# A change to a kernel

A Trainium2 kernel in Tile for eight cores. Each change is traced through the code before it is run; then its result is given, and at the end why.

## The inputs

From the reference program:

~~~python
kernel_name = 'mk_flamingo_gated_d2_seqx_r4_bf2016'
~~~

The reference program's inputs, by name, type and shape, before any split over the cores:

~~~text
x: bfloat16 [16, 256, 256]
ctx_1024: bfloat16 [16, 77, 256]
mask_BxSxS2_ff0: bfloat16 [16, 256, 77]
g_xattn: bfloat16 [2]
g_ffn: bfloat16 [2]
L0_xattn_w_q: bfloat16 [256, 256]
L0_xattn_b_q: bfloat16 [256]
L0_xattn_w_kv: bfloat16 [256, 512]
L0_xattn_b_kv: bfloat16 [512]
L0_xattn_w_out: bfloat16 [256, 256]
L0_xattn_b_out: bfloat16 [256]
L0_ffn_w1: bfloat16 [8, 256, 1024]
L0_ffn_b1: bfloat16 [8, 1024]
L0_ffn_w2: bfloat16 [8, 1024, 256]
L0_ffn_b2: bfloat16 [8, 256]
L0_ffn_wr: bfloat16 [256, 8]
L0_ffn_br: bfloat16 [8]
L1_xattn_wq_kernel: bfloat16 [256, 256]
L1_xattn_wq_bias: bfloat16 [256]
L1_xattn_wk_kernel: bfloat16 [256, 256]
L1_xattn_wk_bias: bfloat16 [256]
L1_xattn_wv_kernel: bfloat16 [256, 256]
L1_xattn_wv_bias: bfloat16 [256]
L1_ffn_Wg: bfloat16 [256, 8]
L1_ffn_bg: bfloat16 [8]
L1_ffn_W1: bfloat16 [8, 256, 256]
L1_ffn_b1: bfloat16 [8, 256]
L1_ffn_W2: bfloat16 [8, 256, 256]
L1_ffn_b2: bfloat16 [8, 256]
~~~

## The kernel

This version passes the check below.

~~~python
import numpy as np
import concourse.bass as bass
import concourse.tile as tile
from concourse import mybir
from concourse.libnrt import PhysicalAddress, get_dma_mask_from_physical, logical_to_physical_core_id
F32 = mybir.dt.float32
BF = mybir.dt.bfloat16
F16 = mybir.dt.float16
I32 = mybir.dt.int32
U32 = mybir.dt.uint32
AF = mybir.ActivationFunctionType
OP = mybir.AluOpType
AX = mybir.AxisListType
ET = mybir.EngineType
ALL = ("core_a", "core_b", "hbm")
Z = 77
E = 8
def input_shard_spec():
    return {
        "x": (ALL, None, None),
        "ctx_1024": (ALL, None, None),
        "mask_BxSxS2_ff0": (ALL, None, None),
    }
def _bf(a):
    import ml_dtypes
    return np.ascontiguousarray(a).astype(ml_dtypes.bfloat16)
def _consts():
    p = np.arange(128)
    ident = np.eye(128)
    ones = np.ones((128, 128))
    tri = (p[:, None] < p[None, :]).astype(np.float64)
    onerow = np.zeros((128, 128))
    onerow[0] = 1
    hm0 = np.zeros((128, 6))
    for c in range(96):
        hm0[c, c // 16] = 1
    big = -1e12
    m_sz = np.where(np.arange(Z)[None, :] >= p[:, None], big, 0.0)
    m_zs = np.zeros((128, 128))
    m_zs[:Z] = np.where(np.arange(Z)[:, None] >= p[None, :], big, 0.0)
    parts = (("ident", ident), ("orow", np.tile(onerow, (1, 2))), ("m_sz", m_sz), ("_", np.zeros((128, 1))), ("m_zs", m_zs), ("ones", ones), ("tri", tri))
    cb = np.concatenate([v for _, v in parts], axis=1)
    off = {}
    o = 0
    for nme, v in parts:
        off[nme] = (o, v.shape[1])
        o += v.shape[1]
    kr = np.zeros((2, 16, 3, 6, 2, Z))
    for h in range(16):
        kr[0, h, h // 6, h % 6] = 1
    for h in range(8):
        kr[1, h, h // 3, h % 3] = 1
    cf = np.zeros((128, 16), np.float32)
    cf[:, 0:8] = np.arange(8)[None, :]
    for c in range(4):
        cf[:, 8 + c] = p + 128 * c
    hmx = np.repeat(hm0[:96], 2 * Z, axis=1)
    return _bf(cb), off, _bf(kr), cf, np.tile(np.arange(512, dtype=np.float16)[None, :], (128, 1)), _bf(hmx)
def kernel(tc, ins, outs, dbg=None):
    nc = tc.nc
    cb_np, cof, kr_np, cf_np, io_np, hmx_np = _consts()
    d_cb = nc.inline_tensor(cb_np, name="c_cb")
    d_kr = nc.inline_tensor(kr_np, name="c_kr")
    d_cf = nc.inline_tensor(cf_np, name="c_cf")
    d_io = nc.inline_tensor(io_np, name="c_io")
    d_hmx = nc.inline_tensor(hmx_np, name="c_hmx")
    out = outs[0]
    with tc.sbuf_pool(name="cst", bufs=1) as cst, tc.sbuf_pool(name="wk", bufs=1) as wk, tc.psum_pool(name="ps", bufs=1) as ps:
        def big(shape=(128, 1024), dt=F32):
            return ps.tile(list(shape), dt, name="big", tag="big", bufs=2)
        def sm(shape=(128, 512), dt=F32):
            return ps.tile(list(shape), dt, name="sm", tag="sm", bufs=2)
        def acc(shape=(128, 512), dt=F32):
            return ps.tile(list(shape), dt, name="acc", tag="acc", bufs=2)
        RB1, RB2 = 0, 64
        rr = "(k p) f -> p k f"
        x = cst.tile([128, 4, 256], BF, name="x")
        nhalf = cst.tile([128, 2], F32, name="nhalf")
        rw = cst.tile([128, 4 * 288 + 3 * 256 + 16], BF, name="rw")
        wz = cst.tile([128, 128], BF, name="wz")
        nc.vector.memset(wz[:], 1.0)
        nc.vector.memset(rw[:, 0:576], 0.0)
        nc.vector.memset(nhalf[:], -0.5)
        xv = ins["x"][:, :, :].rearrange("b (t p) f -> p (b t) f", p=128)
        cb = cst.tile([128, cb_np.shape[1]], BF, name="cb")
        ctx = cst.tile([Z, 2, 256], BF, name="ctx")
        nc.sync.dma_start(out=x[:, 0:2, :], in_=xv[:, 0:2, :])
        nc.scalar.dma_start(out=cb[:, 0:384], in_=d_cb[:, 0:384])
        nc.sync.dma_start(out=ctx[:], in_=ins["ctx_1024"][:, :, :].rearrange("b z f -> z b f"))
        wt = cst.tile([128, 2], F32, name="wt")
        wqp = [cst.tile([128, 2, 288], BF, name=f"wqp{i}") for i in range(2)]
        wkp = [cst.tile([128, 2, 288], BF, name=f"wkp{i}") for i in range(2)]
        wv = [cst.tile([128, 2, 256], BF, name=f"wv{i}") for i in range(2)]
        rows = cst.tile([128, 128], BF, name="rows")
        bqk = [rw[:, j * 288:(j + 1) * 288] for j in range(4)]
        bvb = [rw[:, 1152 + j * 256:1408 + j * 256] for j in range(2)]
        bo = rw[:, 1664:1920]
        brt = [rw[:, 1920 + j * 8:1928 + j * 8] for j in range(2)]
        for i in range(2):
            nc.vector.memset(wqp[i][:, :, 256:288], 0.0)
            nc.vector.memset(wkp[i][:, :, 256:288], 0.0)
        nc.vector.memset(rw[:, 576:1936], 0.0)
        nc.vector.memset(rows[:], 0.0)
        nc.gpsimd.dma_start(out=wkp[0][:, :, 0:256], in_=ins["L0_xattn_w_kv"][:, 0:256].rearrange(rr, p=128))
        def brow(eng, ap, dst):
            eng.dma_start(out=dst[0:1, 0:256], in_=ap.unsqueeze(0))
        brow(nc.scalar, ins["L0_xattn_b_kv"][0:256], bqk[1])
        nc.scalar.dma_start(out=wqp[0][:, :, 0:256], in_=ins["L0_xattn_w_q"][:, :].rearrange(rr, p=128))
        nc.sync.dma_start(out=x[:, 2:4, :], in_=xv[:, 2:4, :])
        hmx = cst.tile([96, 6, 2 * Z], BF, name="hmx")
        nc.sync.dma_start(out=hmx[:], in_=d_hmx[:, :].rearrange("p (j z) -> p j z", j=6))
        tc.keep_in_program_order(nc.scalar.activation(wt[:, 0:1], nhalf[:, 0:1], AF.Exp))
        brow(nc.sync, ins["L0_xattn_b_q"][:], bqk[0])
        nc.gpsimd.dma_start(out=wv[0][:], in_=ins["L0_xattn_w_kv"][:, 256:512].rearrange(rr, p=128))
        kbd = [cst.tile([112, 3, 6 if i == 0 else 3, 2, Z], BF, name=f"kbd{i}") for i in range(2)]
        nc.sync.dma_start(out=kbd[0][96:112], in_=d_kr[0])
        nc.sync.dma_start(out=cb[:, 384:], in_=d_cb[:, 384:])
        brow(nc.sync, ins["L0_xattn_b_kv"][256:512], bvb[0])
        msk = cst.tile([128, 4, Z], BF, name="msk")
        gg = cst.tile([128, 4], BF, name="gg")
        nc.sync.dma_start(out=gg[:, 0:2], in_=ins["g_xattn"][:].partition_broadcast(128))
        nc.sync.dma_start(out=gg[:, 2:4], in_=ins["g_ffn"][:].partition_broadcast(128))
        wout = cst.tile([128, 2, 256], BF, name="wout")
        nc.sync.dma_start(out=wout[:], in_=ins["L0_xattn_w_out"][:, :].rearrange(rr, p=128))
        brow(nc.sync, ins["L0_xattn_b_out"][:], bo)
        nc.sync.dma_start(out=wkp[1][:, :, 0:256], in_=ins["L1_xattn_wk_kernel"][:, :].rearrange(rr, p=128))
        nc.sync.dma_start(out=wv[1][:], in_=ins["L1_xattn_wv_kernel"][:, :].rearrange(rr, p=128))
        brow(nc.sync, ins["L1_xattn_wk_bias"][:], bqk[3])
        brow(nc.sync, ins["L1_xattn_wv_bias"][:], bvb[1])
        nc.sync.dma_start(out=msk[:], in_=ins["mask_BxSxS2_ff0"][:, :, :].rearrange("b (t p) z -> p (b t) z", p=128))
        cf = cst.tile([128, 16], F32, name="cf")
        nc.sync.dma_start(out=cf[:], in_=d_cf[:, :])
        def c(name):
            o, w = cof[name]
            return cb[:, o:o + w]
        ident = c("ident")
        w1 = [cst.tile([128, 2, 1024], BF, name=f"w1_{e}", tag=f"wa{e}") for e in range(E)]
        w2 = [cst.tile([128, 8, 256], BF, name=f"w2_{e}") for e in range(E)]
        wrt = [cst.tile([128, 2, 8], BF, name=f"wrt{i}") for i in range(2)]
        io = cst.tile([128, 512], F16, name="io")
        v1 = cst.tile([128, E, 2, 256], BF, name="v1")
        v2 = cst.tile([128, E, 2, 256], BF, name="v2")
        b2w = cst.tile([128, 256], BF, name="b2w")
        selT = cst.tile([128, 4, 128], BF, name="selT")
        yE_all = cst.tile([128, 4, 2, 512], BF, name="yE")
        yE4 = [yE_all[:, e] for e in range(4)]
        yE = yE4 + yE4
        xE4 = [cst.tile([128, 2, 512], BF, name=f"xE{e}") for e in range(4)]
        xE = xE4 + xE4
        xs = cst.tile([128, 2, 1024], BF, name="xs")
        ys = cst.tile([128, 2, 1024], BF, name="ys")
        def late_loads():
            nc.sync.dma_start(out=rows[RB1:RB1 + 64, :], in_=ins["L0_ffn_b1"][:, :].rearrange("e (i c) -> (e i) c", c=128))
            nc.sync.dma_start(out=rows[80:96, :], in_=ins["L1_ffn_b1"][:, :].rearrange("e (i c) -> (e i) c", c=128))
            nc.sync.dma_start(out=rows[RB2:RB2 + 16, :], in_=ins["L0_ffn_b2"][:, :].rearrange("e (i c) -> (e i) c", c=128))
            brow(nc.sync, ins["L1_xattn_wq_bias"][:], bqk[2])
            nc.sync.dma_start(out=wrt[0][:], in_=ins["L0_ffn_wr"][:, :].rearrange(rr, p=128))
            nc.sync.dma_start(out=brt[0][0:1, :], in_=ins["L0_ffn_br"][:].unsqueeze(0))
            nc.sync.dma_start(out=io[:], in_=d_io[:, :])
            nc.sync.dma_start(out=wqp[1][:, :, 0:256], in_=ins["L1_xattn_wq_kernel"][:, :].rearrange(rr, p=128))
            nc.sync.dma_start(out=kbd[1][96:112], in_=d_kr[1, :, :, 0:3])
            for e in range(E):
                nc.sync.dma_start(out=w1[e][:], in_=ins["L0_ffn_w1"][e].rearrange(rr, p=128))
                nc.sync.dma_start(out=w2[e][:], in_=ins["L0_ffn_w2"][e].rearrange(rr, p=128))
            nc.sync.dma_start(out=wrt[1][:], in_=ins["L1_ffn_Wg"][:, :].rearrange(rr, p=128))
            nc.sync.dma_start(out=brt[1][0:1, :], in_=ins["L1_ffn_bg"][:].unsqueeze(0))
            nc.sync.dma_start(out=v1[:], in_=ins["L1_ffn_W1"][:, :, :].rearrange("e (k p) f -> p e k f", p=128))
            nc.sync.dma_start(out=v2[:], in_=ins["L1_ffn_W2"][:, :, :].rearrange("e (k p) f -> p e k f", p=128))
        def late_fills(after):
            for buf, w in ((yE_all[:].rearrange("p e k n -> p (e k n)"), 4096), (xs[:, 0, 512:1024], 512), (xs[:, 1, 512:1024], 512), (b2w[:], 256)):
                n = w // 256
                v = buf.rearrange("p (n w) -> p n w", n=n)
                nc.gpsimd.tensor_copy(v[:, :, 0:1], after.unsqueeze(1).broadcast_to([128, n, 1]))
                for j in range(n):
                    nc.gpsimd.memset(v[:, j, :], 0.0)
            nc.sync.dma_start(out=b2w[0:8, :], in_=ins["L1_ffn_b2"][:, :])
        tg = cst.tile([128, 4], F32, name="tg")
        nc.gpsimd.memset(kbd[1][0:96].rearrange("p g j b z -> p (g j b z)"), 0.0)
        bTb = cst.tile([128, 64], F32, name="bTb")
        def bias_cols2():
            pT = sm([128, 128])
            nc.tensor.matmul(pT[:, 0:96], lhsT=rows[:], rhs=ident[:, 0:96], start=True, stop=True)
            nc.vector.tensor_copy(bTb[:, 0:16], pT[:, 64:80])
            nc.vector.tensor_copy(bTb[:, 48:64], pT[:, 80:96])
            nc.vector.tensor_copy(bTb[:, 16:48].rearrange("p (a c) -> p a c", c=2), pT[:, 0:64].rearrange("p (a c) -> p a c", c=4)[:, :, 2:4])
        def warm(n, rhs, lhs=None):
            pw = acc()
            for _ in range(n):
                nc.tensor.matmul(pw[:, 0:rhs.shape[1]], lhsT=ident if lhs is None else lhs, rhs=rhs, start=True, stop=True, skip_group_check=True)
        def warm_table(fn, src):
            nc.scalar.activation(wt[0:src.shape[0], 0:1], src, fn)
        inv = float(1.0 / np.sqrt(32.0))
        ctxT = cst.tile([128, 2, 2, Z], BF, name="ctxT")
        warm(24, wz[:], wz[:])
        for b in range(2):
            p = sm([128, 2, 128], BF)
            for k in range(2):
                nc.tensor.transpose(p[:, k, 0:Z], ctx[:, b, k * 128:(k + 1) * 128], ident[0:Z, 0:Z])
            nc.scalar.activation(ctxT[:, :, b, :], p[:, :, 0:Z], AF.Identity)
        va = [cst.tile([Z, 2, 16 if i == 0 else 8, 17 if i == 0 else 33], BF, name=f"va{i}") for i in range(2)]
        def prep_k(i, pool, kts):
            d = 16 if i == 0 else 32
            hg = 96 // d
            for g in range(3):
                if i == 0 or g == 0:
                    pp = (sm if i == 0 and g == 2 else pool)()
                p = pp[:, 0:2 * Z] if i == 0 else pp[:, g * 2 * Z:(g + 1) * 2 * Z]
                for k in range(2):
                    nc.tensor.matmul(p[0:96, :], lhsT=wkp[i][:, k, g * 96:(g + 1) * 96], rhs=ctxT[:, k, :, :].rearrange("p b z -> p (b z)"), start=k == 0, stop=False)
                nc.tensor.matmul(p[0:96, :], lhsT=bqk[2 * i + 1][:, g * 96:(g + 1) * 96], rhs=c("orow")[:, 0:2 * Z], start=False, stop=True)
                nh = min(hg, 256 // d - g * hg)
                if i == 0:
                    kt = wk.tile([96, 2 * Z], BF, name="kt", bufs=3)
                    nc.scalar.activation(kt[:], p[0:96, :], AF.Identity)
                    kts.append((kt, nh))
                    yield
            if i == 1:
                for g in range(3):
                    for j in range(min(hg, 8 - g * hg)):
                        nc.scalar.activation(kbd[i][32 * j:32 * j + 32, g, j].rearrange("p b z -> p (b z)"), pp[32 * j:32 * j + 32, g * 2 * Z:(g + 1) * 2 * Z], AF.Identity)
                yield
        def split_k(eng, kts, g):
            kt, nh = kts[g]
            eng.tensor_tensor(
                out=kbd[0][0:96, g, 0:nh].rearrange("p j b z -> p j (b z)"),
                in0=kt[:].unsqueeze(1).broadcast_to([96, nh, 2 * Z]), in1=hmx[:, 0:nh, :], op=OP.mult)
        def prep_v(i, pool):
            d = 16 if i == 0 else 32
            nc.gpsimd.memset(va[i][:, :, :, d:d + 1], 1.0)
            p = pool()
            for b in range(2):
                o = p[0:Z, b * 256:(b + 1) * 256]
                for k in range(2):
                    nc.tensor.matmul(o, lhsT=ctxT[:, k, b, :], rhs=wv[i][:, k, :], start=k == 0, stop=False, skip_group_check=True)
                nc.tensor.matmul(o, lhsT=c("orow")[:, 0:Z], rhs=bvb[i], start=False, stop=True, skip_group_check=True)
            nc.scalar.activation(va[i][:, :, :, 0:d], p[0:Z, 0:512].rearrange("z (b h d) -> z b h d", b=2, d=d), AF.Identity, scale=1.0 if i == 0 else tg[0:Z, 1:2])
        def ln_stats(xin, b):
            mv = wk.tile([128, 2, 2], F32, name="mv", bufs=3)
            sts = [wk.tile([128, 6], F32, name="st", bufs=4) for _ in range(2)]
            for t in range(2):
                nc.vector.bn_stats(sts[t][:], xin[:, 2 * b + t, :])
            for t in range(2):
                nc.vector.bn_aggr(mv[:, t, :], sts[t][:])
            rs = wk.tile([128, 2], F32, name="rs", bufs=3)
            ve = wk.tile([128, 2], F32, name="ve", bufs=3)
            nc.vector.tensor_scalar(ve[:].unsqueeze(2), mv[:, :, 1:2], 1e-5, None, OP.add)
            nc.gpsimd.tensor_tensor(rs[:], ve[:], nhalf[:], OP.pow)
            return mv, rs
        def ln_norm(xin, b, xn, o, mv, rs):
            for t in range(2):
                nc.vector.tensor_scalar(xn[:, o + t, :], xin[:, 2 * b + t, :], mv[:, t, 0:1], rs[:, t:t + 1], OP.subtract, OP.mult)
        def ln_out(xn, xnT, o, dve, pool=None):
            p = (pool or sm)([128, 2, 256], BF)
            for t in range(2):
                for k in range(2):
                    nc.tensor.transpose(p[:, k, t * 128:(t + 1) * 128], xn[:, o + t, k * 128:(k + 1) * 128], ident)
            if dve:
                nc.vector.tensor_copy(xnT[:, :, o * 128:o * 128 + 256], p[:])
            else:
                nc.scalar.activation(xnT[:, :, o * 128:o * 128 + 256], p[:], AF.Identity)
        lastp = {}
        def attention(i, xin, xout, b):
            H = 16 if i == 0 else 8
            d = 256 // H
            hg = 96 // d
            xn = wk.tile([128, 2, 256], BF, name="xa", bufs=2)
            xnT = wk.tile([128, 2, 256], BF, name="xaT", bufs=2)
            mv, rs = ln_stats(xin, b)
            yield "S"
            ln_norm(xin, b, xn, 0, mv, rs)
            yield "N"
            ln_out(xn, xnT, 0, b == 1 and i == 0, big if i == 0 else sm)
            yield "T"
            qa = wk.tile([112, 3, 256], BF, name="qa", bufs=2)
            for g in range(3):
                p = acc() if g == 2 else sm()
                for k in range(2):
                    nc.tensor.matmul(p[0:96, 0:256], lhsT=wqp[i][:, k, g * 96:(g + 1) * 96], rhs=xnT[:, k, :], start=k == 0, stop=False)
                nc.tensor.matmul(p[0:96, 0:256], lhsT=bqk[2 * i][:, g * 96:(g + 1) * 96], rhs=c("orow"), start=False, stop=True)
                nc.scalar.activation(qa[0:96, g, :], p[0:96, 0:256], AF.Identity, scale=1.0 if i == 0 else inv)
                if g < 2:
                    yield f"q{g}"
            yield "Q"
            nm = wk.tile([128, 2, 112], BF, name="nm", bufs=2)
            nc.gpsimd.memset(nm[:], 0.0)
            def scores(o, g, nh, tt):
                masked = i == 1 or tt == 0
                nc.tensor.matmul(o, lhsT=qa[0:96, g, tt * 128:(tt + 1) * 128], rhs=kbd[i][0:96, g, 0:nh, b, :], start=True, stop=not masked)
                if masked:
                    m = c("m_sz") if i == 0 else msk1[:, 2 * b + tt, :]
                    nc.tensor.matmul(o, lhsT=ident, rhs=m.unsqueeze(1).broadcast_to([128, nh, Z]), start=False, stop=True)
            n2 = H - 2 * hg
            if b == 0:
                for tt in range(2):
                    p = big((128, 2, 512))
                    for g in range(2):
                        scores(p[:, g, 0:hg * Z].rearrange("p (j z) -> p j z", z=Z), g, hg, tt)
                    nc.vector.tensor_reduce(nm[:, tt, 96:96 + 2 * hg].rearrange("p (g j) -> p g j", g=2), p[:, :, 0:hg * Z].rearrange("p g (j z) -> p g j z", z=Z), AX.X, OP.max, negate=True)
                yield "C"
                p = big((128, 2, 512))
                for tt in range(2):
                    scores(p[:, tt, 0:n2 * Z].rearrange("p (j z) -> p j z", z=Z), 2, n2, tt)
                nc.vector.tensor_reduce(nm[:, :, 96 + 2 * hg:96 + H], p[:, :, 0:n2 * Z].rearrange("p t (j z) -> p t j z", z=Z), AX.X, OP.max, negate=True)
            else:
                for tt in range(2):
                    for g in range(3):
                        nh = min(hg, H - g * hg)
                        if tt or g:
                            yield f"C{3 * tt + g}"
                        p = acc()
                        o = p[:, 0:nh * Z].rearrange("p (j z) -> p j z", z=Z)
                        scores(o, g, nh, tt)
                        nc.vector.tensor_reduce(nm[:, tt, 96 + g * hg:96 + g * hg + nh], o, AX.X, OP.max, negate=True)
            yield "D"
            p = sm([128, 256], BF)
            for tt in range(2):
                nc.tensor.transpose(p[0:112, tt * 128:(tt + 1) * 128], nm[:, tt, :], ident)
            nmx = p[96:112, :].unsqueeze(1).broadcast_to([16, 3, 256])
            if b == 0:
                nc.scalar.activation(qa[96:112, :, :], nmx, AF.Identity)
            else:
                nc.vector.tensor_copy(qa[96:112, :, :], nmx)
            yield "M"
            pt = wk.tile([Z, H, 256], BF, name="pt", tag="pt", bufs=2)
            for h0 in range(0, H, 4):
                if h0:
                    yield f"E{h0 // 4}"
                p = big()
                for j in range(4):
                    g, jj = divmod(h0 + j, hg)
                    o = p[0:Z, j * 256:(j + 1) * 256]
                    nc.tensor.matmul(o, lhsT=kbd[i][0:112, g, jj, b, :], rhs=qa[0:112, g, :], start=True, stop=False, skip_group_check=True)
                    if i == 0:
                        nc.tensor.matmul(o[:, 0:Z], lhsT=ident[0:Z, 0:Z], rhs=c("m_zs")[0:Z, 0:Z], start=False, stop=True, skip_group_check=True)
                    else:
                        nc.tensor.matmul(o, lhsT=ident[0:Z, 0:Z], rhs=mskT[:, b, :], start=False, stop=True, skip_group_check=True)
                nc.scalar.activation(pt[:, h0:h0 + 4, :].rearrange("z h s -> z (h s)"), p[0:Z, :], AF.Exp)
            lastp[i] = pt
            yield f"E{H // 4}"
            ao = wk.tile([128, 2, 256], BF, name="ao", bufs=2)
            pvs = []
            def weigh(tt):
                p = acc()
                pv = p[:, 0:H * (d + 1)].rearrange("p (h e) -> p h e", e=d + 1)
                for h in range(H):
                    nc.tensor.matmul(pv[:, h, :], lhsT=pt[:, h, tt * 128:(tt + 1) * 128], rhs=va[i][:, b, h, :], start=True, stop=True, skip_group_check=True)
                pvs.append(pv)
            def scale(tt):
                pv, t = pvs[tt], 2 * b + tt
                rc = wk.tile([128, 16], F32, name="rc", bufs=2)
                nc.vector.reciprocal(rc[:, 0:H].unsqueeze(2), pv[:, :, d:d + 1])
                if i == 0:
                    nc.vector.tensor_tensor(ao[:, tt, :].rearrange("p (h d) -> p h d", d=d), pv[:, :, 0:d], rc[:, 0:H].unsqueeze(2).broadcast_to([128, H, d]), OP.mult)
                else:
                    af = wk.tile([128, 256], F32, name="af", bufs=2)
                    nc.vector.tensor_tensor(af[:].rearrange("p (h d) -> p h d", d=d), pv[:, :, 0:d], rc[:, 0:H].unsqueeze(2).broadcast_to([128, H, d]), OP.mult)
                    nc.gpsimd.tensor_tensor(xout[:, t, :], af[:], xin[:, t, :], OP.add)
            weigh(0)
            yield "V0"
            if b == 0:
                scale(0)
                yield "W0"
            weigh(1)
            yield "V1"
            if b == 1:
                scale(0)
                yield "W0"
            scale(1)
            yield "W1"
            if i == 0:
                pp = sm([128, 2, 2, 128], BF)
                for tt in range(2):
                    for k in range(2):
                        nc.tensor.transpose(pp[:, tt, k, :], ao[:, tt, k * 128:(k + 1) * 128], ident)
                aoT = wk.tile([128, 2, 2, 128], BF, name="aoT", bufs=2)
                nc.vector.tensor_copy(aoT[:], pp[:])
                po = sm([128, 2, 256])
                for tt in range(2):
                    nc.tensor.matmul(po[:, tt, :], lhsT=c("orow")[:, 0:128], rhs=bo, start=tt == 0, stop=False, skip_group_check=True)
                yield "P"
                for tt in range(2):
                    for k in range(2):
                        nc.tensor.matmul(po[:, tt, :], lhsT=aoT[:, tt, k, :], rhs=wout[:, k, :], start=False, stop=k == 1, skip_group_check=True)
                yield "G"
                sl = slice(2 * b, 2 * b + 2)
                nc.vector.scalar_tensor_tensor(out=xout[:, sl, :], in0=po[:], scalar=tg[:, 0:1], in1=xin[:, sl, :], op0=OP.mult, op1=OP.add)
            yield "F"
        def route(i, b, xnT, m8, ix, o):
            pl = sm([128, 2, 8])
            for t in range(2):
                u = o + t
                for k in range(2):
                    nc.tensor.matmul(pl[:, t, :], lhsT=xnT[:, k, u * 128:(u + 1) * 128], rhs=wrt[i][:, k, :], start=k == 0, stop=False)
                nc.tensor.matmul(pl[:, t, :], lhsT=c("orow")[:, 0:128], rhs=brt[i], start=False, stop=True)
            for t in range(2):
                nc.vector.max(m8[:, 2 * b + t, :], pl[:, t, :])
                nc.vector.max_index(ix[:, 2 * b + t, :], m8[:, 2 * b + t, :], pl[:, t, :])
        def moe1(xin, xout, b):
            xn = wk.tile([128, 2, 256], BF, name="xa", bufs=2)
            xnT = wk.tile([128, 2, 256], BF, name="xaT", bufs=2)
            mv, rs = ln_stats(xin, b)
            yield "S"
            ln_norm(xin, b, xn, 0, mv, rs)
            yield "N"
            ln_out(xn, xnT, 0, b == 1)
            yield "T"
            m8 = wk.tile([128, 4, 8], F32, name="m8", bufs=2)
            ix = wk.tile([128, 4, 8], U32, name="ix", bufs=2)
            route(1, b, xnT, m8, ix, 0)
            sl = slice(2 * b, 2 * b + 2)
            ixf = wk.tile([128, 2], BF, name="ixf", bufs=2)
            nc.vector.tensor_copy(ixf[:].unsqueeze(2), ix[:, sl, 0:1])
            yield "R"
            p = sm([128, 2, 128])
            for t in range(2):
                nc.tensor.matmul(p[:, t, :], lhsT=ixf[:, t:t + 1].broadcast_to([128, 128]), rhs=ident, start=True, stop=True, skip_group_check=True)
            ixr = wk.tile([128, 256], BF, name="ixr", bufs=2)
            nc.vector.tensor_copy(ixr[:], p[:].rearrange("p t s -> p (t s)"))
            nc.vector.tensor_scalar(selT[:, sl, :].rearrange("p t s -> p (t s)"), ixr[:], cf[:, 8:9], None, OP.is_equal)
            yield "K"
            mk = wk.tile([128, E, 256], BF, name="mk", bufs=2)
            hE = wk.tile([128, E, 2, 256], BF, name="hE", tag="pt", bufs=2)
            def up(e2):
                ph = big((128, 2, 2, 256))
                for j in range(2):
                    e = 2 * e2 + j
                    for it in range(2):
                        for k in range(2):
                            nc.tensor.matmul(ph[:, j, it, :], lhsT=v1[:, e, k, it * 128:(it + 1) * 128], rhs=xnT[:, k, :], start=k == 0, stop=k == 1, skip_group_check=True)
                for j in range(2):
                    e = 2 * e2 + j
                    for it in range(2):
                        nc.scalar.activation(hE[:, e, it, :], ph[:, j, it, :], AF.Gelu, bias=bTb[:, 48 + 2 * e + it:49 + 2 * e + it])
            ys2 = []
            def down(e2, t):
                if e2 == 0:
                    y = acc([128, 256])
                    ys2.append(y)
                    nc.tensor.matmul(y[:], lhsT=selT[:, 2 * b + t, :], rhs=b2w[:], start=True, stop=False, skip_group_check=True)
                for e in (2 * e2, 2 * e2 + 1):
                    for it in range(2):
                        nc.tensor.matmul(ys2[t][:], lhsT=hE[:, e, it, t * 128:(t + 1) * 128], rhs=v2[:, e, it, :], start=False, stop=e == E - 1 and it == 1, skip_group_check=True)
                if e2 == E // 2 - 1:
                    nc.vector.scalar_tensor_tensor(out=xout[2 * b + t][:], in0=ys2[t][:], scalar=tg[:, 3:4], in1=xin[:, 2 * b + t, :], op0=OP.mult, op1=OP.add)
            def gate(e2):
                for e in (2 * e2, 2 * e2 + 1):
                    nc.vector.tensor_scalar(mk[:, e, :], ixr[:], float(e), None, OP.is_equal)
                    nc.vector.tensor_tensor(hE[:, e], hE[:, e], mk[:, e, :].unsqueeze(1).broadcast_to([128, 2, 256]), OP.mult)
            up(0)
            yield "U0"
            up(1)
            yield "U1"
            up(2)
            yield "U2"
            for e2 in range(E // 2):
                gate(e2)
                down(e2, 0)
                if e2:
                    down(e2 - 1, 1)
                if e2 == E // 2 - 1:
                    down(e2, 1)
                yield f"D{e2}"
                if e2 + 3 < E // 2:
                    up(e2 + 3)
                    yield f"U{e2 + 3}"
        def moe0_in(xin, b, st):
            if b == 0:
                st["xn"] = wk.tile([128, 4, 256], BF, name="xn", bufs=1)
                st["xnT"] = wk.tile([128, 2, 512], BF, name="xnT", bufs=2)
                st["m8"] = wk.tile([128, 4, 8], F32, name="m8", bufs=2)
                st["ix"] = wk.tile([128, 4, 8], U32, name="ix", bufs=2)
            mv, rs = ln_stats(xin, b)
            st["rs"] = rs[:, 0:1]
            yield "S"
            ln_norm(xin, b, st["xn"], 2 * b, mv, rs)
            yield "N"
            ln_out(st["xn"], st["xnT"], 2 * b, b == 1)
            yield "T"
            route(0, b, st["xnT"], st["m8"], st["ix"], 2 * b)
            yield "R"
        def moe0(xin, xout, stt):
            nit = 8
            xn, m8, ix = stt["xn"], stt["m8"], stt["ix"]
            sel = wk.tile([128, 4, 16], BF, name="sel", bufs=2)
            iob = cf[:, 0:8].unsqueeze(1).broadcast_to([128, 4, 8])
            ixb = ix[:, :, 0:1].broadcast_to([128, 4, 8])
            nc.vector.tensor_tensor(sel[:, :, 0:8], iob, ixb, OP.is_gt)
            nc.vector.tensor_tensor(sel[:, :, 8:16], iob, ixb, OP.is_equal)
            gs = wk.tile([128, 4], F32, name="gs", bufs=2)
            gd = wk.tile([128, 4], F32, name="gd")
            nc.vector.tensor_tensor(gd[:].unsqueeze(2), m8[:, :, 1:2], m8[:, :, 0:1], OP.subtract)
            nc.scalar.activation(gd[:], gd[:], AF.Exp)
            warm_table(AF.Gelu, gd[:, 0:1])
            pc = sm([128, 512])
            for t in range(4):
                nc.tensor.matmul(pc[:, 0:16], lhsT=c("ones"), rhs=sel[:, t, :], start=t == 0, stop=t == 3)
            cnt = wk.tile([128, 16], I32, name="cnt", bufs=2)
            nc.vector.tensor_copy(cnt[:, 0:8], pc[:, 0:8])
            nc.vector.tensor_scalar(cnt[:, 8:16], pc[:, 8:16], 1.0, None, OP.max)
            pr = sm([128, 4, 8])
            for t in range(4):
                nc.tensor.matmul(pr[:], lhsT=c("ones"), rhs=sel[:, t, 0:8].unsqueeze(1).broadcast_to([128, 4, 8]), start=t == 0, stop=False, skip_group_check=True)
            for t in range(3):
                nc.tensor.matmul(pr[:, t + 1:4, :], lhsT=c("ones"), rhs=sel[:, t, 8:16].unsqueeze(1).broadcast_to([128, 3 - t, 8]), start=False, stop=False, skip_group_check=True)
            nc.tensor.matmul(pr[:], lhsT=c("tri"), rhs=sel[:, :, 8:16], start=False, stop=True, skip_group_check=True)
            pos = wk.tile([128, 4, 8], F32, name="pos", bufs=2)
            nc.vector.tensor_tensor(pos[:], pr[:], sel[:, :, 8:16], OP.mult)
            slot = wk.tile([128, 4], F32, name="slot", bufs=2)
            nc.vector.tensor_reduce(slot[:], pos[:], AX.X, OP.add)
            sl16 = wk.tile([128, 4], F16, name="sl16", bufs=2)
            nc.vector.tensor_copy(sl16[:], slot[:])
            perm = wk.tile([128, 4, 512], BF, name="perm", tag="perm", bufs=1)
            for t in range(4):
                nc.vector.tensor_scalar(perm[:, t, :], io[:], slot[:, t:t + 1], None, OP.is_equal)
            warm(12, ident)
            px = [sm(), sm()]
            for t in range(4):
                for k in range(2):
                    nc.tensor.matmul(px[k][:], lhsT=xn[:, t, k * 128:(k + 1) * 128], rhs=perm[:, t, :], start=t == 0, stop=t == 3)
            nc.vector.tensor_copy(xs[:, 0, 0:512], px[0][:])
            nc.scalar.activation(xs[:, 1, 0:512], px[1][:], AF.Identity)
            gi = wk.tile([128, 4], F32, name="gi")
            nc.vector.tensor_scalar(gi[:], gd[:], 1.0, None, OP.add)
            nc.vector.reciprocal(gi[:], gi[:])
            nc.vector.tensor_scalar(gs[:], gi[:], tg[:, 2:3], None, OP.mult)
            yield "sorted"
            _, ov = nc.values_load_multi_w_load_instructions(cnt[0:1, 0:8], engines=(ET.DVE, ET.Pool), min_val=0, max_val=512, skip_runtime_bounds_check_because="prefix counts over 512 tokens")
            _, cv = nc.values_load_multi_w_load_instructions(cnt[0:1, 8:16], engines=(ET.PE, ET.Activation, ET.DVE), min_val=1, max_val=512, skip_runtime_bounds_check_because="counts over 512 tokens, clamped to 1 or more")
            def window(e):
                eng = nc.vector if e < 4 else nc.gpsimd
                eng.tensor_copy(xE[e][:], xs[:, :, bass.ds(ov[e], 512)])
            for e in range(1, 4):
                window(e)
            one = (1, 1)
            for e in range(0, E, 2):
                nc.tensor.move_shape([nc.tensor.shape_register(2 * e + j) for j in range(4)], [[(1 - j % 2, cv[e + j // 2]), one, one, one] for j in range(4)])
                nc.scalar.move_shape([nc.scalar.shape_register(2 * e + j) for j in range(4)], [[(1, cv[e + j // 2]), (512, 2) if j % 2 else one, one, one] for j in range(4)])
            for e in range(0, E, 4):
                nc.vector.move_shape([nc.vector.shape_register(e + j) for j in range(4)], [[(1, cv[e + j]), one, one, one] for j in range(4)])
            def up(e, hT):
                sp, sz = nc.tensor.shape_register(2 * e), nc.tensor.shape_register(2 * e + 1)
                sa, sa2 = nc.scalar.shape_register(2 * e), nc.scalar.shape_register(2 * e + 1)
                def mm(o, it, start):
                    for k in range(2):
                        nc.tensor.matmul(o.shape_from_register(sp), lhsT=w1[e][:, k, it * 128:(it + 1) * 128], rhs=(xE[e][:, k, :] if e else xs[:, k, 0:512]).shape_from_register(sp), start=start and k == 0, stop=k == 1)
                for i4 in range(0, nit, 4):
                    pb = big((128, 2, 512))
                    for j in range(2):
                        r = RB1 + e * nit + i4 + j
                        nc.tensor.matmul(pb[:, j, :].shape_from_register(sp), lhsT=rows[:], rhs=ident[:, r:r + 1].broadcast_to([128, 512]).shape_from_register(sz), start=True, stop=False)
                        mm(pb[:, j, :], i4 + j, False)
                    nc.scalar.activation(hT[:, i4:i4 + 2, :].shape_from_register(sa2), pb[:].shape_from_register(sa2), AF.Gelu)
                    yield
                    for j in (2, 3):
                        p1 = sm()
                        mm(p1[:], i4 + j, True)
                        nc.scalar.activation(hT[:, i4 + j, :].shape_from_register(sa), p1[:].shape_from_register(sa), AF.Gelu, bias=bTb[:, 14 + e * 4 + i4 // 2 + j:15 + e * 4 + i4 // 2 + j])
                        yield
            def down(e, hT):
                sp, sv = nc.tensor.shape_register(2 * e), nc.vector.shape_register(e)
                for f in range(2):
                    py = acc()
                    for it in range(nit):
                        nc.tensor.matmul(py[:].shape_from_register(sp), lhsT=w2[e][:, it, f * 128:(f + 1) * 128], rhs=hT[:, it, :].shape_from_register(sp), start=it == 0, stop=it == nit - 1)
                        if it == nit // 2 - 1:
                            yield
                    nc.vector.tensor_scalar((yE[e][:, f, :] if e else ys[:, f, 0:512]).shape_from_register(sv), py[:].shape_from_register(sv), bTb[:, e * 2 + f:e * 2 + f + 1], None, OP.add)
                    yield
                if e:
                    nc.vector.tensor_copy(ys[:, :, bass.ds(ov[e], 512)], yE[e])
                yield
            hTs = [wk.tile([128, nit, 512], BF, name="hT", tag="pt", bufs=2)]
            for _ in up(0, hTs[0]):
                pass
            p = acc()
            for t in range(4):
                nc.tensor.matmul(p[:, t * 128:(t + 1) * 128], lhsT=sl16[:, t:t + 1].broadcast_to([128, 128]), rhs=ident, start=True, stop=True, skip_group_check=True)
            slb = wk.tile([128, 512], F16, name="slb", bufs=1)
            nc.vector.tensor_copy(slb[:], p[:])
            permT = wk.tile([128, 4, 512], BF, name="permT", bufs=1)
            for q in range(4):
                nc.vector.tensor_scalar(permT[:, q, :], slb[:], cf[:, 8 + q:9 + q], None, OP.is_equal)
            for e in range(E):
                dn = down(e, hTs[e])
                if e + 1 < E:
                    if e + 4 < E:
                        window(e + 4)
                    hTs.append(wk.tile([128, nit, 512], BF, name="hT", tag="pt", bufs=2))
                    for j, _ in enumerate(up(e + 1, hTs[-1])):
                        if j:
                            next(dn, None)
                for _ in dn:
                    pass
            warm_table(AF.Exp, hTs[-1][:, nit - 1, 0:1])
            yield "looped"
            ysT = wk.tile([128, 4, 256], BF, name="ysT", tag="perm", bufs=1)
            warm(6, ident)
            for q2 in range(2):
                p = sm([128, 2, 2, 128], BF)
                for q in range(2):
                    for f in range(2):
                        cc = (2 * q2 + q) * 128
                        nc.tensor.transpose(p[:, q, f, :], ys[:, f, cc:cc + 128], ident)
                if q2:
                    nc.vector.tensor_copy(ysT[:, 2 * q2:2 * q2 + 2, :], p[:].rearrange("p q f c -> p q (f c)"))
                else:
                    nc.scalar.activation(ysT[:, 2 * q2:2 * q2 + 2, :], p[:].rearrange("p q f c -> p q (f c)"), AF.Identity)
            warm(4, ident)
            px = [acc([128, 256]), acc([128, 256]), sm([128, 256]), sm([128, 256])]
            for b in range(2):
                for t in (2 * b, 2 * b + 1):
                    p = px[t]
                    for q in range(4):
                        nc.tensor.matmul(p[:], lhsT=permT[:, q, t * 128:(t + 1) * 128], rhs=ysT[:, q, :], start=q == 0, stop=q == 3)
                    nc.vector.scalar_tensor_tensor(out=xout[:, t, :], in0=p[:], scalar=gs[:, t:t + 1], in1=xin[:, t, :], op0=OP.mult, op1=OP.add)
                if b:
                    warm(20, ident)
                yield f"x{b}"
        def steps(*gens):
            for g in gens:
                next(g, None)
        def run(gens, text):
            for w in text.split():
                got = next(gens[int(w[0])])
                assert got == w[1:], (w, got)
        x1 = cst.tile([128, 4, 256], F32, name="x1", tag="xr", bufs=2)
        msk1 = cst.tile([128, 4, Z], BF, name="msk1")
        mskT = cst.tile([Z, 2, 256], BF, name="mskT")
        def prep_m():
            nc.gpsimd.tensor_scalar(msk1[:], msk[:], -1e9, None, OP.mult)
            p = big([128, 2, 256], BF)
            for b in range(2):
                for t in range(2):
                    nc.tensor.transpose(p[0:Z, b, t * 128:(t + 1) * 128], msk1[:, 2 * b + t, :], ident)
            nc.scalar.activation(mskT[:], p[0:Z], AF.Identity)
        ag = (attention(0, x, x1, 0), attention(0, x, x1, 1))
        with tc.manual_schedule(engines={ET.DVE, ET.Activation, ET.PE, ET.Pool}):
            run(ag, "0S 0N")
            warm(5, wz[:], wz[:])
            kts = []
            k0 = prep_k(0, acc, kts)
            steps(k0, k0)
            warm(3, wz[:], wz[:])
            run(ag, "0T")
            steps(k0)
            warm(4, wz[:], wz[:])
            split_k(nc.vector, kts, 0)
            run(ag, "1S")
            split_k(nc.gpsimd, kts, 2)
            run(ag, "0q0 0q1 0Q")
            split_k(nc.vector, kts, 1)
            run(ag, "1N")
            run(ag, "1T 0C 1q0 1q1 1Q 0D")
            nc.scalar.activation(tg[:], gg[:], AF.Tanh)
            prep_v(0, sm)
            run(ag, "1C1 1C2 0M 1C3 0E1 1C4 0E2 1C5 1D 0E3 1M 0E4 1E1 1E2 0V0 0W0 1E3 0V1 0W1 1E4")
            late_loads()
            st0 = {}
            ag += (moe0_in(x1, 0, st0), moe0_in(x1, 1, st0))
            run(ag, "0P 0G 0F 2S 1V0 1V1 1W0 1W1 1P 1G 2N 1F 2T")
            for _ in prep_k(1, big, None):
                pass
            prep_v(1, big)
            prep_m()
            run(ag, "3S 2R")
            bias_cols2()
            warm(8, ident)
            run(ag, "3N 3T")
            warm(4, ident)
            run(ag, "3R")
            warm(10, ident)
            x2 = cst.tile([128, 4, 256], F32, name="x2", tag="xr", bufs=2)
            g0 = moe0(x1, x2, st0)
            next(g0)
        late_fills(st0["rs"])
        if dbg is not None:
            nc.gpsimd.dma_start(out=dbg["x1"][:, :, :].rearrange("t p f -> p t f"), in_=x1[:])
        next(g0)
        x3 = cst.tile([128, 4, 256], F32, name="x3", tag="xr", bufs=2)
        mine = [cst.tile([128, 256], BF, name=f"mine{t}") for t in range(4)]
        every = [cst.tile([128, 7, 256], BF, name=f"every{t}", tag=f"wa{t}") for t in range(4)]
        with tc.collective(replica_groups=[list(range(8))], shared_outs=[v[:] for v in every], sems=4) as cc:
            with tc.manual_schedule(engines={ET.DVE, ET.Activation, ET.PE, ET.Pool}):
                ag = (attention(1, x2, x3, 0), attention(1, x2, x3, 1), moe1(x3, mine, 0), moe1(x3, mine, 1))
                next(g0)
                run(ag, "0S")
                next(g0)
                run(ag, "0N 1S 0T 0q0 0q1 0Q 1N 0C 1T 0D 0M 1q0 1q1 0E1 1Q 0E2 1C1 1C2 1C3 1C4 1C5 1D 1M 0V0 0W0 0V1 0W1 1E1 1E2")
                warm_table(AF.Gelu, lastp[1][0:Z, 7, 255:256])
                run(ag, "2S 1V0 1V1 2N 1W0 1W1 2T 3S 2R 2K 2U0 2U1 3N 2U2 2D0 3T 2U3 2D1 3R 3K 3U0 2D2 3U1 2D3 3U2 3D0 3U3 3D1 3D2 3D3")
            if dbg is not None:
                nc.gpsimd.dma_start(out=dbg["x2"][:, :, :].rearrange("t p f -> p t f"), in_=x2[:])
                nc.gpsimd.dma_start(out=dbg["x3"][:, :, :].rearrange("t p f -> p t f"), in_=x3[:])
            for arm in tc.SwitchCoreId([ET.Pool, ET.SP]):
                par = arm.node_id_4
                first = arm.logical - arm.logical % 8
                phys = [logical_to_physical_core_id(first % 128 + r, par, trn_type="TRN2") for r in range(8)]
                rank = arm.logical % 8
                if rank:
                    pa = PhysicalAddress.from_phys(phys[0], node_id=par)
                    for t in range(4):
                        cc.remote_dma(every[t][:, rank - 1, :], mine[t][:], remote_sem=cc.sems[t], pid=pa.pnc, routing_id=pa.rid, dma_engine_mask=get_dma_mask_from_physical(phys[rank], phys[0]))
                else:
                    cc.wait_entry_barrier(synchronizes=[v[:] for v in every])
                    inc = sum(bin(get_dma_mask_from_physical(phys[r], phys[0])).count("1") for r in range(1, 8))
                    ov = out[:, :, :].rearrange("(r b) (t p) f -> p r b t f", r=8, p=128)
                    for t in range(4):
                        if t == 2:
                            for u in range(2):
                                cc.wait_inc(cc.sems[u], inc, acquire=[every[u][:]])
                                nc.sync.dma_start(out=ov[:, 1:8, u // 2, u % 2, :], in_=every[u][:])
                        nc.sync.dma_start(out=ov[:, 0, t // 2, t % 2, :], in_=mine[t][:])
                    for t in range(2, 4):
                        cc.wait_inc(cc.sems[t], inc, acquire=[every[t][:]])
                        nc.sync.dma_start(out=ov[:, 1:8, t // 2, t % 2, :], in_=every[t][:])
~~~

## The check

Each version is built for the chip and then run in the instruction-level simulator with its race detector on. The run must end, and the outputs must be finite and agree with the reference within bounds. A version can fail by a data race, a semaphore race, a deadlock, NaN or inf, wrong values, a read of memory that it has not written, or a refusal by the build. The simulator fills memory that was never written with NaN and refuses most reads of bytes that still belong to an earlier tile. Tile gives a tile its slot at its first write; tiles of one tag take their slots in the order in which the code first writes them, while other ready work may be reordered; a deadlock over slots is found when the kernel is built.

## Change 1, to the kernel above

~~~diff
--- before.py
+++ after.py
@@ -81,6 +81,8 @@
         nc.vector.memset(wz[:], 1.0)
         nc.vector.memset(rw[:, 0:576], 0.0)
         nc.vector.memset(nhalf[:], -0.5)
+        startup = tc.manual_schedule(engines={ET.Activation, ET.SP, ET.Pool})
+        startup.__enter__()
         xv = ins["x"][:, :, :].rearrange("b (t p) f -> p (b t) f", p=128)
         cb = cst.tile([128, cb_np.shape[1]], BF, name="cb")
         ctx = cst.tile([Z, 2, 256], BF, name="ctx")
@@ -109,7 +111,7 @@
         nc.sync.dma_start(out=x[:, 2:4, :], in_=xv[:, 2:4, :])
         hmx = cst.tile([96, 6, 2 * Z], BF, name="hmx")
         nc.sync.dma_start(out=hmx[:], in_=d_hmx[:, :].rearrange("p (j z) -> p j z", j=6))
-        tc.keep_in_program_order(nc.scalar.activation(wt[:, 0:1], nhalf[:, 0:1], AF.Exp))
+        nc.scalar.activation(wt[:, 0:1], nhalf[:, 0:1], AF.Exp)
         brow(nc.sync, ins["L0_xattn_b_q"][:], bqk[0])
         nc.gpsimd.dma_start(out=wv[0][:], in_=ins["L0_xattn_w_kv"][:, 256:512].rearrange(rr, p=128))
         kbd = [cst.tile([112, 3, 6 if i == 0 else 3, 2, Z], BF, name=f"kbd{i}") for i in range(2)]
@@ -130,6 +132,7 @@
         nc.sync.dma_start(out=msk[:], in_=ins["mask_BxSxS2_ff0"][:, :, :].rearrange("b (t p) z -> p (b t) z", p=128))
         cf = cst.tile([128, 16], F32, name="cf")
         nc.sync.dma_start(out=cf[:], in_=d_cf[:, :])
+        startup.__exit__(None, None, None)
         def c(name):
             o, w = cof[name]
             return cb[:, o:o + w]
@@ -183,8 +186,8 @@
             nc.vector.tensor_copy(bTb[:, 0:16], pT[:, 64:80])
             nc.vector.tensor_copy(bTb[:, 48:64], pT[:, 80:96])
             nc.vector.tensor_copy(bTb[:, 16:48].rearrange("p (a c) -> p a c", c=2), pT[:, 0:64].rearrange("p (a c) -> p a c", c=4)[:, :, 2:4])
-        def warm(n, rhs, lhs=None):
-            pw = acc()
+        def warm(n, rhs, lhs=None, pool=None):
+            pw = (pool or acc)()
             for _ in range(n):
                 nc.tensor.matmul(pw[:, 0:rhs.shape[1]], lhsT=ident if lhs is None else lhs, rhs=rhs, start=True, stop=True, skip_group_check=True)
         def warm_table(fn, src):
@@ -269,7 +272,7 @@
             yield "S"
             ln_norm(xin, b, xn, 0, mv, rs)
             yield "N"
-            ln_out(xn, xnT, 0, b == 1 and i == 0, big if i == 0 else sm)
+            ln_out(xn, xnT, 0, False, acc if i == 0 and b == 1 else big if i == 0 else sm)
             yield "T"
             qa = wk.tile([112, 3, 256], BF, name="qa", bufs=2)
             for g in range(3):
@@ -402,7 +405,7 @@
             yield "S"
             ln_norm(xin, b, xn, 0, mv, rs)
             yield "N"
-            ln_out(xn, xnT, 0, b == 1)
+            ln_out(xn, xnT, 0, True)
             yield "T"
             m8 = wk.tile([128, 4, 8], F32, name="m8", bufs=2)
             ix = wk.tile([128, 4, 8], U32, name="ix", bufs=2)
@@ -411,13 +414,6 @@
             ixf = wk.tile([128, 2], BF, name="ixf", bufs=2)
             nc.vector.tensor_copy(ixf[:].unsqueeze(2), ix[:, sl, 0:1])
             yield "R"
-            p = sm([128, 2, 128])
-            for t in range(2):
-                nc.tensor.matmul(p[:, t, :], lhsT=ixf[:, t:t + 1].broadcast_to([128, 128]), rhs=ident, start=True, stop=True, skip_group_check=True)
-            ixr = wk.tile([128, 256], BF, name="ixr", bufs=2)
-            nc.vector.tensor_copy(ixr[:], p[:].rearrange("p t s -> p (t s)"))
-            nc.vector.tensor_scalar(selT[:, sl, :].rearrange("p t s -> p (t s)"), ixr[:], cf[:, 8:9], None, OP.is_equal)
-            yield "K"
             mk = wk.tile([128, E, 256], BF, name="mk", bufs=2)
             hE = wk.tile([128, E, 2, 256], BF, name="hE", tag="pt", bufs=2)
             def up(e2):
@@ -448,6 +444,13 @@
                     nc.vector.tensor_tensor(hE[:, e], hE[:, e], mk[:, e, :].unsqueeze(1).broadcast_to([128, 2, 256]), OP.mult)
             up(0)
             yield "U0"
+            p = sm([128, 2, 128])
+            for t in range(2):
+                nc.tensor.matmul(p[:, t, :], lhsT=ixf[:, t:t + 1].broadcast_to([128, 128]), rhs=ident, start=True, stop=True, skip_group_check=True)
+            ixr = wk.tile([128, 256], BF, name="ixr", bufs=2)
+            nc.vector.tensor_copy(ixr[:], p[:].rearrange("p t s -> p (t s)"))
+            nc.vector.tensor_scalar(selT[:, sl, :].rearrange("p t s -> p (t s)"), ixr[:], cf[:, 8:9], None, OP.is_equal)
+            yield "K"
             up(1)
             yield "U1"
             up(2)
@@ -650,7 +653,7 @@
             run(ag, "0q0 0q1 0Q")
             split_k(nc.vector, kts, 1)
             run(ag, "1N")
-            run(ag, "1T 0C 1q0 1q1 1Q 0D")
+            run(ag, "0C 1T 1q0 1q1 1Q 0D")
             nc.scalar.activation(tg[:], gg[:], AF.Tanh)
             prep_v(0, sm)
             run(ag, "1C1 1C2 0M 1C3 0E1 1C4 0E2 1C5 1D 0E3 1M 0E4 1E1 1E2 0V0 0W0 1E3 0V1 0W1 1E4")
@@ -685,9 +688,13 @@
                 next(g0)
                 run(ag, "0S")
                 next(g0)
-                run(ag, "0N 1S 0T 0q0 0q1 0Q 1N 0C 1T 0D 0M 1q0 1q1 0E1 1Q 0E2 1C1 1C2 1C3 1C4 1C5 1D 1M 0V0 0W0 0V1 0W1 1E1 1E2")
+                run(ag, "0N 1S 0T 0q0 0q1 0Q 1N 0C 1T 0D 1q0 1q1 0M 1Q 0E1 1C1 1C2 0E2 1C3 1C4 1C5 1D 1M")
+                warm(5, ident, pool=big)
+                run(ag, "0V0 0W0 0V1 0W1 1E1 1E2")
                 warm_table(AF.Gelu, lastp[1][0:Z, 7, 255:256])
-                run(ag, "2S 1V0 1V1 2N 1W0 1W1 2T 3S 2R 2K 2U0 2U1 3N 2U2 2D0 3T 2U3 2D1 3R 3K 3U0 2D2 3U1 2D3 3U2 3D0 3U3 3D1 3D2 3D3")
+                run(ag, "2S 1V0 1V1")
+                warm(5, ident, pool=big)
+                run(ag, "2N 2T 1W0 1W1 2R 2U0 2K 2U1 3S 2U2 2D0 3N 2U3 3T 2D1 3R 3U0 3K 2D2 3U1 2D3 3U2 3D0 3U3 3D1 3D2 3D3")
             if dbg is not None:
                 nc.gpsimd.dma_start(out=dbg["x2"][:, :, :].rearrange("t p f -> p t f"), in_=x2[:])
                 nc.gpsimd.dma_start(out=dbg["x3"][:, :, :].rearrange("t p f -> p t f"), in_=x3[:])
~~~

### Trace

1. The diff, hunk by hunk.
 - H1 and H3 open and close `startup = tc.manual_schedule(engines={ET.Activation, ET.SP, ET.Pool})` around the first loads. They touch the start-up DMAs and the Exp activation.
 - H2 drops `tc.keep_in_program_order` from that activation. It touches `wt` and `nhalf`.
 - H4 gives `warm` a `pool` argument, so its PSUM tag may be `big`.
 - H5 evacuates attention's `ln_out` by ScalarE always. For i=0, b=1 the tag becomes `acc`, not `big`.
 - H6 evacuates moe1's `ln_out` by VectorE for both b.
 - H7 and H8 move the K block (`sm` tile, `ixr`, `selT`) from before `up(0)` to after `yield "U0"`.
 - H9 swaps `1T 0C` into `0C 1T`.
 - H10 reorders the layer-1 text and adds two `warm(5, ident, pool=big)`.

2. H1 to H3. Does the entered object close properly? `__enter__` is called once, and `__exit__(None, None, None)` follows the `cf` load before any other manual block opens, so nothing nests. Can the fixed order block? On ACT the order is the `cb` DMA, brow into `bqk[1]`, the `wqp[0]` DMA, then Exp. The brow destination is rw columns 288:576, zeroed by `nc.vector.memset(rw[:, 0:576], 0.0)` before the region. Exp reads `nhalf`, also set before it. On Pool there are only two DMAs, into wkp[0] columns 0:256 and wv[0]; the memset of wkp covers 256:288. On SP, `bvb[0]` and the later rows need `nc.vector.memset(rw[:, 576:1936], 0.0)`. VectorE memsets wait for nothing from SP, ACT or Pool: each destination column they share with a DMA is zeroed earlier in program order. No cycle. All destinations are single-slot `cst` tiles with their own names, so no slot wait arises.

3. H2. Who orders `wt[:, 0:1]` with later `warm_table` writes? They are tracked writes on one tile, and no compute reads `wt`. The activation keeps its place because ACT is in the region's set. Closed.

4. H4, shapes. `(pool or acc)()` with `big` gives [128,1024] F32, two banks. The matmul writes `pw[:, 0:128]`, 512 bytes, inside one bank. PSUM stays 2×2 + 2 + 2 = 8 banks. Nothing reads the tile, so unwritten columns are never seen, and the slot is free once the five matmuls end. Its `start=True` clears bits only in its own bank.

5. H5, expression. `acc if i == 0 and b == 1 else big if i == 0 else sm` gives big, acc, sm, sm for (0,0), (0,1), (1,0), (1,1). The tile is [128,2,256] BF, 1024 bytes, one bank. The transposes fill 128-column runs of even length on 4-byte starts, which the Trainium skill's PSUM page says land at their own addresses. ScalarE reads bf16 from PSUM; the same page permits any dtype for reads.

6. H5 with H9, slots in layer 0. The `acc` order is warm(24), warm(5), k g0, k g1, warm(3), warm(4), 0Q g=2, 1T, 1Q g=2, then the 1C tiles. 1T takes warm(4)'s slot, which no reader holds. 1Q g=2 takes the slot of 0Q's g=2, whose ACT copy precedes on ACT. The first 1C tile takes 1T's slot, freed by an ACT copy ahead of 1Q's copies. The `big` order is 0T, 0C tt=0, 0C tt=1, 0D. 0C tt=1 waits on 0T's ACT copy, and 0D waits on the tt=0 reduce. All releases lie earlier.

7. H9, engine orders. Could PE and VectorE cross? PE: 0C scores, 1T transposes, 1q0. VectorE: split_k(0), 1S, split_k(1), 1N, 0C reduces, 0D reduce. 0C needs kbd groups 0 and 1 (both splits issued) and qa from 0q0 and 0q1. 1T needs `xn` from 1N, which comes before the reduces and needs only Pool's pow, issued in 1S ahead of split_k(2). ACT: 0Q copies, 1T copy, 1q copies. Each wait points backward in the program text. Labels for b=0 run S N T q0 q1 Q C D and for b=1 S N T q0 q1 Q, so the asserts hold.

8. H10, labels in layer 1. Attention with H=8 yields E1 and E2. Stream 0: S N T q0 q1 Q C D M E1 E2 V0 W0 V1 W1; the text gives exactly that. Stream 1: S N T q0 q1 Q C1..C5 D M E1 E2 V0 V1 W0 W1; matches. Moe1 is now S N T R U0 K U1 U2 D0 U3 D1 D2 D3. Text for 2: S N T R U0 K U1 U2 D0 U3 D1 D2 D3. For 3: S N T R U0 K U1 U2 D0 U3 D1 D2 D3. No assert fires.

9. Attention's new order. 0M now follows 1q0 and 1q1. The `sm` order is 1q0, 1q1, 0M; 0M takes 1q0's slot, freed by an ACT copy issued ahead of 0M's own ACT copy. 0E1 reads qa[0:112]; rows 96:112 come from 0M, which precedes it. 1E1 follows 1M. The `big` order is 0C, 0C, 0D, 0E1, 0E2, warm, 1E1, 1E2, warm, 2U0. The first warm waits on 0E1's exp and 1E1 on 0E2's exp, both earlier on ACT. 1C tiles use `acc` with a VectorE reduce each.

10. Are the `acc` slots exhausted while 1W0 and 1W1 are delayed? 1V0 and 1V1 hold both. Until 1W1 the text issues warm on `big`, 2N and 2T. 2T uses `sm` by `(pool or sm)`. No `acc` tile is first written between, so no block. The next is `y = acc([128, 256])` in 2D0, after both scales. 2D1 writes the second. 3D0 needs the first one released by the `scalar_tensor_tensor` in 2D3, which is earlier.

11. VectorE order there: 2S stats, 2N, 2T copy, 1W0, 1W1, 2R. 2S reads x3 tokens 0 and 1, written by Pool in 0W0 and 0W1. 2N needs Pool's pow of 2S, ahead of 1W's Pool adds. The 2T copy waits on PE transposes, queued behind 1V0, 1V1 and warm; those need pt from 1E2's exp and acc slots released by 0W0 and 0W1. All earlier. 3S follows 1W1, so x3 tokens 2 and 3 are written, and the Pool-to-VectorE dependency is tracked by tile.

12. H7 and H8, moved K block. Does anything use `ixr` or `selT` before K? `gate` reads `ixr` and `down` reads `selT` first at D0; K precedes in both streams. `up` uses v1, `xnT`, `bTb` only. The local `p` is not captured by the closures. The block's matmuls need `ixf` from R, and its `sm` slot is 2T's, released by the VectorE copy of 2T. `selT[:, sl, :]` is separate for b=0 and b=1.

13. Work slots. `pt` tag: pt0, pt1, hE0, hE1. hE0 first writes in 2U0; pt0's last reader is 0V1. hE1 writes in 3U0; pt1's readers are 1V0, 1V1 and `warm_table(AF.Gelu, lastp[1]...)`, all earlier, and `lastp[1]` is pt1 because 1E2 is later than 0E2. `xaT`: 2T reuses attention 0's (last read 0Q), 3T attention 1's (last read 1Q). `xa` likewise, last read at 0T and 1T. `mv` and `rs`, three slots: 3S reuses 0S's, consumed at 0N. `st`, four slots: aggregates follow at once.

14. Late PE and VectorE crossing. 3N follows 2D0's gate, which waits on gelu of U0. 2U3 waits on gelu of U1, and 3T on 3N. ACT's gelus wait only on PE matmuls issued earlier. 3K after 3U0 mirrors step 12. No backward wait appears, and H6's VectorE copy of bf16 PSUM into SBUF is legal.

15. Weighing. No fault was met. The riskiest new access is 2T and the two warms issued while 1V0 and 1V1 hold both `acc` slots; it closes on `pool=big` and `(pool or sm)`. What remains open is how the builder treats a manual block that includes SP; the printed lines show no conflict there. A pass is expected.

Verdict before the run: it passes the check (chance of passing: 88 in 100).

### Result

The version passed the check.

## Why change 1 passed

A near version deadlocked:

~~~text
concourse.bass_interp.DeadlockException: Deadlock detected!
Tile acc_1702 (needed by I-1703, InstMatmult from kernel.py::192) is waiting for a slot of tag 'acc' (without tag= or offset=, a tile's tag is its name) of pool 'ps' (bufs=2); all of that tag's slots are held by acc_1684, acc_1693.
If the tiles on a line above must be live at the same time, raise bufs= for their tag or give some of them another tag.
Core 0, ins I-1704, InstMatmult from kernel.py::192 deadlocked waiting for instruction I-1703, InstMatmult from kernel.py::192 to start in instruction I-1704
[cut]
~~~

From that version to this one:

~~~diff
--- before.py
+++ after.py
@@ -187,6 +187,6 @@
             nc.vector.tensor_copy(bTb[:, 48:64], pT[:, 80:96])
             nc.vector.tensor_copy(bTb[:, 16:48].rearrange("p (a c) -> p a c", c=2), pT[:, 0:64].rearrange("p (a c) -> p a c", c=4)[:, :, 2:4])
-        def warm(n, rhs, lhs=None):
-            pw = acc()
+        def warm(n, rhs, lhs=None, pool=None):
+            pw = (pool or acc)()
             for _ in range(n):
                 nc.tensor.matmul(pw[:, 0:rhs.shape[1]], lhsT=ident if lhs is None else lhs, rhs=rhs, start=True, stop=True, skip_group_check=True)
@@ -690,9 +690,9 @@
                 next(g0)
                 run(ag, "0N 1S 0T 0q0 0q1 0Q 1N 0C 1T 0D 1q0 1q1 0M 1Q 0E1 1C1 1C2 0E2 1C3 1C4 1C5 1D 1M")
-                warm(5, ident)
+                warm(5, ident, pool=big)
                 run(ag, "0V0 0W0 0V1 0W1 1E1 1E2")
                 warm_table(AF.Gelu, lastp[1][0:Z, 7, 255:256])
                 run(ag, "2S 1V0 1V1")
-                warm(5, ident)
+                warm(5, ident, pool=big)
                 run(ag, "2N 2T 1W0 1W1 2R 2U0 2K 2U1 3S 2U2 2D0 3N 2U3 3T 2D1 3R 3U0 3K 2D2 3U1 2D3 3U2 3D0 3U3 3D1 3D2 3D3")
             if dbg is not None:
~~~

The riskiest place is the second added warm-up, in `run(ag, "2S 1V0 1V1")`, `warm(5, ident, pool=big)`, then `run(ag, "2N 2T 1W0 1W1 ...`. Each `weigh` takes an `acc` tile, and tag `acc` has two slots, so 1V0 and 1V1 hold both until `scale` reads them in 1W0 and 1W1.

In the near version the call is `warm(5, ident)`, so `pw = acc()` asks for a third. Inside the manual region PE keeps text order: 2T's transposes stand behind the warm matmuls. VectorE's 2T copy waits on those transposes and stands ahead of the reads of 1W0 and 1W1, the only ways to free a slot. That is a cycle.

The message names `acc_1702`, needed by I-1703, with `acc_1684` and `acc_1693` as holders. Both gaps are nine: one tile and eight per-head matmuls at H = 8. The printed hunk puts line 192, where I-1703 stands, at the matmul inside `warm`, and only 1V0 followed at once by 1V1 puts two such gaps before a warm-up. So the holders are 1V0 and 1V1, and the waiter is the second warm-up.

`pw = (pool or acc)()` with `pool=big` moves the tile to tag `big`, whose two slots are freed by the 1E1 and 1E2 exps, already issued on ACT. 2T itself uses `sm`. The deciding rule, two slots per tag with a wait for release, is in the code and the message.

On a chip. No chip run of this version is shown, and a pass in the simulator leaves that open.

The trace in hindsight. The forecast was right, and step 10 decided it: 1V0 and 1V1 hold both `acc` slots, with only `big` and `sm` PSUM tiles first written until 1W1. Step 11 supplies the VectorE order that would close the cycle.

Step 15 is false in "the two warms issued while 1V0 and 1V1 hold both": only the second is. The first comes before 0V0, after the 1C reduces that free `acc`, so its `pool=big` was not what avoided this deadlock.

Step 2 is false in "The brow destination is rw columns 288:576": `dst[0:1, 0:256]` writes columns 288:544 of partition 0.

The pass settles step 15's open doubt about a manual block that includes SP, for the checker. Step 2 took that treatment as given.

To carry over. When a filler matmul is added to a manually ordered stream, list the live tiles of its PSUM tag at that point. Check that the instruction releasing a slot does not stand, on its own engine, behind one that waits for later work on the filler's engine.
